# A change to a kernel

A Trainium2 kernel in raw Bass. Each change is traced through the code before it is run; then its result is given, and at the end why.

## The inputs

From the reference program:

~~~python
kernel_name = 'mk_xattn_seq_d1_seqx_r8_9db978'
~~~

The reference program's inputs, by name, type and shape:

~~~text
x: float32 [8, 56, 256]
ctx_2048: float32 [8, 1500, 256]
L0_xattn_ln1_scale: float32 [256]
L0_xattn_ln1_offset: float32 [256]
L0_xattn_wq1: float32 [256, 2048]
L0_xattn_bq1: float32 [2048]
L0_xattn_wk1: float32 [256, 2048]
L0_xattn_bk1: float32 [2048]
L0_xattn_wv1: float32 [256, 2048]
L0_xattn_bv1: float32 [2048]
L0_xattn_wo1: float32 [2048, 256]
L0_xattn_bo1: float32 [256]
L0_xattn_bias_k1: float32 [1, 1, 16, 128]
L0_xattn_bias_v1: float32 [1, 1, 16, 128]
L0_xattn_ln2_scale: float32 [256]
L0_xattn_ln2_offset: float32 [256]
L0_xattn_wq2: float32 [256, 2048]
L0_xattn_bq2: float32 [2048]
L0_xattn_wk2: float32 [256, 2048]
L0_xattn_bk2: float32 [2048]
L0_xattn_wv2: float32 [256, 2048]
L0_xattn_bv2: float32 [2048]
L0_xattn_wo2: float32 [2048, 256]
L0_xattn_bo2: float32 [256]
L0_xattn_bias_k2: float32 [1, 1, 16, 128]
L0_xattn_bias_v2: float32 [1, 1, 16, 128]
L0_xattn_ln_mlp_scale: float32 [256]
L0_xattn_ln_mlp_offset: float32 [256]
L0_xattn_w_fc1: float32 [256, 1024]
L0_xattn_b_fc1: float32 [1024]
L0_xattn_w_fc2: float32 [1024, 256]
L0_xattn_b_fc2: float32 [256]
~~~

## The kernel

This version passes the check below. Parts that the changes do not touch are left out, as marked.

~~~python
import concourse.bass as bass
from concourse import mybir
from contextlib import ExitStack
F32 = mybir.dt.float32
F32R = mybir.dt.float32r
ALU = mybir.AluOpType
ACT = mybir.ActivationFunctionType
X = mybir.AxisListType.X
ds = bass.ds
LAYERS, B, Q, D, H, K, T, F = 2, 8, 56, 256, 16, 128, 1500, 1024
P = 128
DC = D // P
ROWS = B * Q
RG = 4
RGP = ROWS // RG
FLAT = Q * H
TILES = FLAT // P
# ... lines 18 to 23 stand in the diff
PT_COLS = T // PIECES
BANK = 512
HALVES = 2
GT = (4, 3)
GROUPS = B * HALVES
STEPS = HALVES * NCT
LAYER_STEPS = B * STEPS
SUB_LAG, PV_LAG = 14, 17
RING = 4
NAT_STEPS = (9, 13, 17, 21)
TR_STEPS = (18, 22, 26, 30)
SPLIT_NEXT, SPLIT_SECOND = (12, 15), (0, 4)
EARLY = NT - GT[1]
NAT_W = 2 * D + 2
# ... lines 38 to 42 left out
HI, LO = 0, 1
TERMS = ((HI, HI), (HI, LO), (LO, HI))
COL_LN = 0
COL_BQ = COL_LN + 3 * 2 * DC
COL_BV = COL_BQ + LAYERS * H
COL_B1 = COL_BV + LAYERS * H
N_COLS = COL_B1 + FT
# ... lines 50 to 58 stand in the diff
        def sb(name, shape, dtype):
            size = 4
            for n in shape[1:]:
                size *= n
            at = place_at[0]
            place_at[0] += (size + 31) // 32 * 32
            return nc.alloc_sbuf_tensor_at(name, shape, dtype, offset=at)
        def sem(name):
            return stack.enter_context(nc.semaphore(name))
        qt_at = place_at[0]
        qt = sb("qt", [P, DC, B, FLAT], F32)
        nat_stage = sb("nat_stage", [CT, PCT, D], F32)
        tr_stage = sb("tr_stage", [P, DC, PT_COLS], F32)
        xres = sb("xres", [RGP, RG, D], F32)
        ident = sb("ident", [P, P], F32)
# ... lines 74 to 92 stand in the diff
        minus_half = sb("minus_half", [RGP, RG], F32)
        ln_y = sb("ln_y", [RGP, RG], F32)
        ln_t = sb("ln_t", [RGP, RG], F32)
# ... lines 96 to 98 left out
        dk_first = sb("dk_first", [P, 4 * K], F32)
        g_prod = [sb(f"g_prod{s}", [P, DC, K], F32) for s in range(2)]
        act_ready = sb("act_ready", [P, 1], F32)
# ... lines 102 to 117 stand in the diff
        place_at[0] = at_slots0
        w_raw = [sb(f"w_raw{u}", [P, 2 * D], F32) for u in range(4)]
        w = [sb(f"w{u}", [P, 2, 2 * D], F32R) for u in range(4)]
# ... lines 121 to 123 left out
        lb_rows = sb("lb_rows", [H, ROWS], F32)
# ... lines 125 to 148 left out
        psum = stack.enter_context(nc.psum_tensor("psum", [P, 8 * BANK], F32))
        bank = [psum[:, i * BANK:(i + 1) * BANK] for i in range(8)]
# ... lines 151 to 153 left out
        NB_BANK, MT_BANK, OT_BANK = bank[6], bank[7], bank[7]
        OT_LAST = bank[1]
        PICK_BANK, LB_BANK, IDLE_BANK = bank[2], bank[4], bank[1]
        LN_BANK = [bank[7], bank[2]]
# ... lines 158 to 160 left out
        Y_BANK = [bank[3], bank[4], bank[6], bank[5]]
        zeroed, filled = sem("zeroed"), sem("filled")
        x_in = [sem(f"x_in{g}") for g in range(RG)]
        tables_in, consts_in, bo_in = sem("tables_in"), sem("consts_in"), sem("bo_in")
        setup_step = sem("setup_step")
        cq_step, cq_ready, dv_ready = sem("cq_step"), sem("cq_ready"), sem("dv_ready")
        nat_in, tr_in = sem("nat_in"), sem("tr_in")
        nat_hi, nat_lo, tr_hi, tr_lo = sem("nat_hi"), sem("nat_lo"), sem("tr_hi"), sem("tr_lo")
        w_in = [sem(f"w_in{u}") for u in range(4)]
        w_hi, w_lo, w_used = sem("w_hi"), sem("w_lo"), sem("w_used")
        hrow_in, vrow_in = sem("hrow_in"), sem("vrow_in")
        dk_ready, dk_written = sem("dk_ready"), sem("dk_written")
        dk_first_in, dk_rest_in = sem("dk_first_in"), sem("dk_rest_in")
        gp_ready, gp_used = sem("gp_ready"), sem("gp_used")
        ln_stats, ln_aggr, ln_chain, ln_pow = sem("ln_stats"), sem("ln_aggr"), sem("ln_chain"), sem("ln_pow")
        xn_ready, xt_mm = sem("xn_ready"), sem("xt_mm")
# ... lines 177 to 191 stand in the diff
        dv80_step, p80_hi, p80_lo = sem("dv80_step"), sem("p80_hi"), sem("p80_lo")
        pm_ready, oth_early, oth_hi, oth_lo = sem("pm_ready"), sem("oth_early"), sem("oth_hi"), sem("oth_lo")
        c_mm, c_hi, c_lo, g32_ready = sem("c_mm"), sem("c_hi"), sem("c_lo"), sem("g32_ready")
# ... lines 195 to 210 stand in the diff
        def start(eng, name):
            for counter in started_by[name]:
                eng.sem_inc(counter, INIT)
        qt_flat = qt[:].rearrange("p c b f -> p c (b f)")
        def head_rows_of(h):
            return qt[:].rearrange("p c b (t h e) -> p c (b t) h e", h=H, e=TQ)[:, :, :, ds(h, 1)].rearrange(
                "p c n a e -> p c n (a e)")
        def by_tile(ap):
            return ap.rearrange("p c (n e) -> p c n e", e=TQ)
# ... lines 220 to 231 stand in the diff
            nat = ctx[0:CT, ds(p * (PCT * NAT_W) + N_TR, PCT * NAT_W)].rearrange("p (t d) -> p t d", t=PCT)
# ... lines 233 to 245 stand in the diff
            return i, h, c
        def tiles_of(b, h):
            return ds(b * TILES + h * GT[0], GT[h])
        block = stack.enter_context(nc.Block())
        @block.sync
        def _(sp):
            def load_weight(job, u, products):
                sp.wait_ge(w_lo, INIT + job - 3)
                settle(sp)
                if products is not None:
                    sp.wait_ge(gp_ready, INIT + products)
                    settle(sp)
                sp.dma_start(w_raw[u][:], weights[ds(job, 1)].rearrange("a p n -> (a p) n")).then_inc(w_in[u], 16)
            def load_bias(m):
                sp.wait_ge(xb_ready, INIT + m * RG)
# ... lines 261 to 266 left out
            def load_nat(batch, n, p):
                sp.wait_ge(nat_lo, INIT + n)
                settle(sp)
                sp.dma_start(nat_stage[:], ctx_nat[ds(batch, 1), ds(p, 1)].rearrange(
                    "a b t c d -> (a b t) c d")).then_inc(nat_in, 16)
            def load_tr(batch, n, p):
                sp.wait_ge(tr_lo, INIT + n)
# ... lines 274 to 276 left out
            sp.dma_start(hrow[:], head_rows).then_inc(hrow_in, 16)
            for g in range(RG):
                sp.dma_start(xres[:, g], x_rows[:, g]).then_inc(x_in[g], 16)
            sp.dma_start(ident[:], ident_in).then_inc(tables_in, 16)
            sp.dma_start(col[:], cols).then_inc(tables_in, 16)
            sp.wait_ge(dk_ready, INIT + 1)
            sp.dma_start(dk_rows.rearrange("l (h k) -> h l k", h=H), hdiff[:]).then_inc(dk_written, 16)
            sp.wait_ge(zeroed, INIT + 1)
            for g in range(3):
                sp.dma_start(vrow[32 * g:32 * g + H], value_rows).then_inc(vrow_in, 16)
            for u in range(2, 4):
# ... lines 288 to 294 stand in the diff
                sp.wait_ge(c_mm, INIT + l * H)
                settle(sp)
                sp.dma_start(dk_rest[:], dk_rows[l:l + 1, 4 * K:H * K].rearrange(
                    "a n -> (a n)").partition_broadcast(P)).then_inc(dk_rest_in, 16)
                with sp.Fori(0, QUADS - 1) as quad:
                    for u in range(4):
                        load_weight(l * JOBS + quad * 4 + (u + 4), u, l * H + quad * 4 + (u + 1))
                        if u == 0:
                            load_nat(0, l * (B * PIECES) + quad, quad)
                        if u == 2:
# ... lines 305 to 322 stand in the diff
                batch_loads(0, True, False)
                with sp.Fori(1, B - 1) as b:
                    batch_loads(b, False, False)
                batch_loads(B - 1, False, True)
                sp.wait_ge(pt_lo, INIT + l * LAYER_STEPS + (LAYER_STEPS - NCT))
                settle(sp)
                for u in range(4):
                    load_weight(l * JOBS + (H + u), u, l * H + (H - 3 + u))
                with sp.Fori(0, QUADS) as quad:
# ... lines 332 to 341 left out
        def _(pool):
# ... lines 343 to 353 left out
            def tr_part_lo(n, p):
                hi_part, lo_part = piece_views(p)[2:]
                pool.wait_ge(tr_hi, INIT + n + 1)
                settle(pool)
                nc.gpsimd.tensor_tensor(lo_part, tr_stage[:], as_f32(hi_part), ALU.subtract).then_inc(tr_lo, 1)
            def split_q(b, h, half, n):
                src = qt_flat[:, half, ds(b * FLAT + h * GT[0] * P, GT[h] * P)]
                nc.gpsimd.tensor_copy(qs[h][:, HI, half], src).then_inc(qs_hi, 1)
                pool.wait_ge(qs_hi, INIT + n + 1)
                settle(pool)
                nc.gpsimd.tensor_tensor(qs[h][:, LO, half], src, as_f32(qs[h][:, HI, half]),
                                        ALU.subtract).then_inc(qs_lo, 1)
            def norm(m):
                pool.wait_ge(ln_chain, INIT + m * LN_CHAIN + 1)
                settle(pool)
                nc.gpsimd.tensor_tensor(ln_y[:], ln_v[:], minus_half[:], ALU.pow).then_inc(ln_pow, 1)
# ... lines 370 to 378 stand in the diff
            for u in range(2):
                weight_lo(u, u)
            pool.wait_ge(h_lo, INIT + DC)
            for u in range(2, 4):
                weight_lo(u, u)
            for l in range(LAYERS):
                with pool.Fori(0, QUADS - 1) as quad:
                    for u in range(4):
                        weight_lo(l * JOBS + quad * 4 + (u + 4), u)
                        if u == 1:
                            nat_part_lo(l * (B * PIECES) + quad, quad)
                    tr_part_lo(l * (B * PIECES) + quad, quad)
                nat_part_lo(l * (B * PIECES) + PIECES - 1, PIECES - 1)
                tr_part_lo(l * (B * PIECES) + PIECES - 1, PIECES - 1)
# ... lines 393 to 399 stand in the diff
                    for k in range(STEPS):
                        i, h, c = lagging(k, SUB_LAG)
                        if i >= 0 or not first:
                            weights_lo(b, i, h, c)
                        if k in SPLIT_SECOND:
                            half = SPLIT_SECOND.index(k)
                            if half == 0:
                                pool.wait_ge(s_mm, INIT + l * LAYER_STEPS + b * STEPS + 1)
                                settle(pool)
# ... lines 409 to 418 left out
                        if k in SPLIT_NEXT and not last:
                            half = SPLIT_NEXT.index(k)
# ... lines 421 to 470 left out
        def _(pe):
            mm = nc.tensor.matmul
# ... lines 473 to 475 left out
            def norm_transposes(m):
                for g in range(RG):
                    pe.wait_ge(xn_ready, INIT + m * RG + g + 1)
                    settle(pe)
                    for c in range(DC):
                        last = nc.tensor.transpose(LN_BANK[c][:, g * RGP:(g + 1) * RGP],
# ... lines 482 to 484 left out
            def first_queries(m, n, job):
# ... lines 486 to 497 left out
                for c in range(DC):
                    pe.wait_ge(h_lo, INIT + m * DC + c + 1)
                    for u in range(2):
                        last = term(u, HI, LO, c)
# ... lines 502 to 507 left out
            def project(out_bank, u, moving, ready, more):
                for m, terms in ((HI, (HI, LO)), (LO, (HI,))):
                    counter, value, step = ready[m]
                    for c in range(DC):
                        if c == 0 or step:
                            pe.wait_ge(counter, value + c * step)
                        for a in terms:
                            last = mm(out_bank, w[u][:, a, c * P:(c + 1) * P], moving(m, c),
# ... lines 516 to 519 left out
            def queries(u, n, job):
                pe.wait_ge(w_lo, INIT + job + 1)
                pe.wait_ge(q_lo, INIT + n - 3)
                project(Q_BANK[u][:, 0:ROWS], u, lambda m, c: ht[:, m, c, :], h_ready(l), False).then_inc(q_mm, 1)
            def carried_queries(u, n):
                bank_of = QP_BANK[u % 2]
                pe.wait_ge(qp_out, INIT + 2 * (n - 1))
                pe.wait_ge(q_lo, INIT + n + 1)
                for c in range(DC):
                    for a, m in TERMS:
                        last = mm(bank_of[c][:, 0:ROWS], w[u][:, a, D + c * P:D + (c + 1) * P], qh[u][:, m, :],
                                  start=(a, m) == (HI, HI), stop=(a, m) == (LO, HI))
                    last.then_inc(qp_mm if c == 0 else w_used, 1)
# ... lines 533 to 556 stand in the diff
                          skip_group_check=True)
            def context_transposes(j0, j1, out_bank):
                n = j1 - j0
                for half in range(DC):
                    for j in range(j0, j1):
                        at = (half * n + (j - j0)) * P
                        last = nc.tensor.transpose(out_bank[:, at:at + P], on[:, j, half * P:(half + 1) * P], ident[:])
                last.then_inc(ot_mm, 1)
# ... lines 565 to 585 left out
            def row_group(u, g, first, last_head):
                rows = slice(g * RGP, (g + 1) * RGP)
                for a, m in TERMS:
                    last = mm(Y_BANK[g][0:RGP, 0:D], cs[u][:, a, rows], w[u][:, m, D:2 * D],
                              start=first and (a, m) == (HI, HI), stop=last_head and (a, m) == (LO, HI))
                return last
            def output_rows(u, n, first):
                pe.wait_ge(c_lo, INIT + n + 1)
                for g in range(RG):
                    last = row_group(u, g, first, False)
                last.then_inc(w_used, 1)
            def last_output_rows(n):
# ... lines 598 to 603 left out
                for g in range(2, RG):
                    row_group(2, g, False, False)
                    last = row_group(3, g, False, True)
# ... lines 607 to 622 left out
            pe.wait_ge(tables_in, 16 * N_TABLES)
            norm_transposes(0)
            keep_busy(4)
            for l in range(LAYERS):
                def extra_logits():
                    pe.wait_ge(gp_used, INIT + (l + 1) * H)
                    settle(pe)
                    pe.wait_ge(q_lo, INIT + (l + 1) * H)
                    for c in range(DC):
                        last = mm(LB_BANK[0:H, 0:ROWS], g_cols[:, c, :], ht32[:, c, :],
                                  start=(c == 0), stop=(c == DC - 1))
                    last.then_inc(lb_mm, 1)
                def query_quad(quad, first_quad, last_quad):
                    for u in range(4):
# ... lines 637 to 644 stand in the diff
                query_quad(0, True, False)
# ... lines 646 to 661 stand in the diff
                        pe.wait_ge(nat_lo, INIT + l * (B * PIECES) + b * PIECES + (i // STEPS) * PIECES + c // PCT + 1)
                    pe.wait_ge(pt_lo, INIT + l * LAYER_STEPS + b * STEPS + (i + 1))
                    for j in range(GT[h]):
                        if c == 0 and out_banks is O_LAST and j < 2:
                            pe.wait_ge(copied, INIT + (l + 1) * LAYER_STEPS)
                        elif c == 0 and out_banks is O_LAST:
                            pe.wait_ge(on_act, INIT + (l + 1) * (2 * GROUPS) - 3)
                        elif c == 0 and j in (0, 2):
                            pe.wait_ge(on_act, INIT + l * (2 * GROUPS) + b * 4 + (i // NCT) * 2 + j // 2 - 1)
                        elif c == 0 and j == 1:
                            pe.wait_ge(on_dve, INIT + l * (3 * B) + b * 3 + (i // STEPS) * 3 + h)
                        last = weighted_context(h, c, j, out_banks[j])
                    last.then_inc(pv_mm, 1)
                def group_transposes(b, h, pair, out_bank):
# ... lines 676 to 679 left out
                    else:
                        pe.wait_ge(ot_out, INIT + done + 1)
                    context_transposes(2 * pair, min(2 * pair + 2, GT[h]), out_bank)
                def batch_steps(b, first, tail):
                    for k in range(PV_LAG if tail else STEPS):
                        h, c = divmod(k, NCT)
                        before = (b - 1 if h == 0 else b, 1 - h)
                        group = l * GROUPS + b * 2 + h
                        if not tail:
                            pe.wait_ge(copied, INIT + l * LAYER_STEPS + b * STEPS + (k - 1))
                            if c == 0 and not (first and h == 0):
                                pe.wait_ge(qs_lo, INIT + l * (2 * GROUPS - 2) + b * 4 + 2 * h)
                            if h == 0 and c % PCT == 0 and not first:
                                pe.wait_ge(tr_lo, INIT + l * (B * PIECES) + b * PIECES + c // PCT + 1)
# ... lines 694 to 699 stand in the diff
                        if i >= 0 or not first:
                            group_contexts(b, i, ph, pc, O_LAST if tail and ph else O_BANK)
                        if c == 1 and (h == 1 or not first) and k < NCT + (0 if tail else 2):
                            pe.wait_ge(max_ready, INIT + group)
                            pe.wait_ge(sub_done, INIT + (group - 1) * NCT)
                            spread_max(1 - h)
                        if c in (6, 8) and not first:
                            if c == 6:
                                pe.wait_ge(max_ready, INIT + group)
# ... lines 709 to 713 left out
                pe.wait_ge(on_act, INIT + (l + 1) * (2 * GROUPS) - 2)
                pe.wait_ge(on_dve, INIT + (l + 1) * (3 * B) - 1)
                residual(l)
                pe.wait_ge(on_act, INIT + (l + 1) * (2 * GROUPS) - 1)
                pe.wait_ge(on_dve, INIT + (l + 1) * (3 * B))
# ... lines 719 to 724 stand in the diff
                    last = mm(PICK_BANK[0:EXTRA, j * NT:(j + 1) * NT], pick[:, j, :], pn_extra[:],
                              start=(j == 0), stop=True, skip_group_check=True)
                last.then_inc(pn_picked, 1)
# ... lines 728 to 741 left out
        def _(act):
            go = nc.scalar.activation
# ... lines 744 to 747 left out
            def norm(m):
                at = m * (2 * DC) + COL_LN
# ... lines 750 to 759 left out
            act.wait_ge(tables_in, 16 * N_TABLES)
            for u in range(4):
                act.wait_ge(w_in[u], 16)
                go(w[u][:, HI, :], w_raw[u][:], ACT.Copy).then_inc(w_hi, 1)
                if u == 1:
                    norm(0)
            for l in range(LAYERS):
                def query_hi(u, h):
                    act.wait_ge(q_mm, INIT + l * H + h + 1)
                    go(qh[u][:, HI, :], Q_BANK[u][:, 0:ROWS], ACT.Identity,
                       bias=col[:, ds(l * H + h + COL_BQ, 1)]).then_inc(q_hi, 1)
                def query_quad(quad, last_quad):
                    for u in range(4):
# ... lines 773 to 778 stand in the diff
                                act.wait_ge(w_used, INIT + l * JOBS + h + 1)
                            go(head_rows_of(h)[:, c], QP_BANK[u % 2][c][:, 0:ROWS].rearrange("p (n e) -> p n e", e=TQ),
                               ACT.Copy, scale=SCALE).then_inc(qp_out, 1)
                        if not last_quad:
                            weight_hi(l * JOBS + quad * 4 + (u + 4), u, l * 8 + quad + 1)
                query_hi(0, 0)
                with act.Fori(0, QUADS - 1) as quad:
# ... lines 786 to 802 stand in the diff
                def transposed_context(b, h, pair):
                    j0, j1 = 2 * pair, min(2 * pair + 2, GT[h])
                    act.wait_ge(ot_mm, INIT + l * (2 * GROUPS) + b * 4 + (2 * h + pair + 1))
                    go(qt_flat[:, :, ds(b * FLAT + (h * GT[0] + j0) * P, (j1 - j0) * P)],
                       OT_BANK[:, 0:DC * (j1 - j0) * P].rearrange("p (c r) -> p c r", c=DC),
                       ACT.Copy).then_inc(ot_out, 1)
                def batch_steps(b, first, tail):
                    for k in range(PV_LAG if tail else STEPS):
                        h, c = divmod(k, NCT)
                        group = l * GROUPS + b * 2 + h
                        if c == 5 and not first:
                            normalized(b - 1, h, O_BANK)
                        i, ph, pc = lagging(k, SUB_LAG)
# ... lines 816 to 830 stand in the diff
                            weight_hi(l * JOBS + H, 0, l * 8 + 4)
                batch_steps(0, True, False)
                with act.Fori(1, B) as b:
                    batch_steps(b, False, False)
                batch_steps(B, False, True)
                act.wait_ge(ot_out, INIT + (l + 1) * (2 * GROUPS) - 2)
                for s in range(2):
                    go(by_tile(oth[s][:, HI])[:, :, 0:EARLY], head_rows_of(s)[:, :, 0:EARLY],
                       ACT.Copy).then_inc(oth_early, 1)
# ... lines 840 to 842 left out
                act.wait_ge(ot_mm, INIT + (l + 1) * (2 * GROUPS) - 1)
# ... lines 844 to 890 left out
        def _(dve):
# ... lines 892 to 899 left out
            def norm(m, while_waiting):
# ... lines 901 to 916 left out
                for c in (1, 0):
# ... lines 918 to 920 left out
                    at = m * (2 * DC) + (COL_LN + c)
# ... lines 922 to 983 left out
            for l in range(LAYERS):
# ... lines 985 to 988 left out
                def query_quad(quad, first_quad, last_quad):
                    for u in range(4):
# ... lines 991 to 1000 left out
                        if u == 3:
                            tr_part_hi(l * (B * PIECES) + quad, quad)
# ... lines 1003 to 1007 left out
                        key_bias_product(l, u, u, 0, True)
                dve.wait_ge(dk_rest_in, l * 16 + 16)
                query_quad(0, True, False)
# ... lines 1011 to 1032 stand in the diff
                    if c == 1:
                        dve.wait_ge(copied, INIT + l * LAYER_STEPS + b * STEPS + k)
# ... lines 1035 to 1072 stand in the diff
                    for k in range(PV_LAG if tail else STEPS):
                        h, c = divmod(k, NCT)
                        if c == 5 and not first:
                            normalized(b - 1, h, O_BANK)
                        i, ph, pc = lagging(k, SUB_LAG)
                        if (i >= 0 or not first) and not (tail and i >= 0):
                            shifted(b, i, ph, pc)
                        if c >= 1 and not tail:
# ... lines 1081 to 1083 left out
                        if k in NAT_STEPS and not first and not tail:
                            p = NAT_STEPS.index(k)
                            dve.wait_ge(pv_mm, scored - STEPS + NCT + PCT * (p + 1))
# ... lines 1087 to 1151 left out
def kernel(**inputs):
# ... lines 1153 to 1161 left out
        return np.concatenate([first, second], axis=2)
# ... lines 1163 to 1170 left out
    bias_k, bias_v = both("bias_k").reshape(LAYERS, H, K), both("bias_v").reshape(LAYERS, H, K)
    bk, bv, bq = (both(n).reshape(LAYERS, H, K) for n in ("bk", "bv", "bq"))
    ctx_in = a["ctx_2048"]
    mask = np.zeros((EXTRA, H), np.float32)
    for g in range(3):
        mask[32 * g:32 * g + H] = np.eye(H, dtype=np.float32)
    pick = np.zeros((P, TQ, EXTRA), np.float32)
# ... lines 1178 to 1185 stand in the diff
        "ctx_tr": ctx_in.reshape(B, PIECES, PT_COLS, DC, P).transpose(0, 1, 4, 3, 2),
        "weights": np.concatenate(tiles),
        "cols": cols,
        "out_bias": np.stack([a["bo1"], a["bo2"], a["b_fc2"]]),
        "head_rows": np.stack([bias_k, bk, bq]).transpose(2, 0, 1, 3),
        "value_rows": np.stack([bias_v, bv]).transpose(2, 0, 1, 3),
# ... lines 1192 to 1204 stand in the diff
~~~

## The check

Each version is built for the chip and then run in the instruction-level simulator with its race detector on. The run must end, and the outputs must be finite and agree with the reference within bounds. A version can fail by a data race, a semaphore race, a deadlock, NaN or inf, wrong values, a read of memory that it has not written, or a refusal by the build. The simulator fills memory that was never written with NaN and refuses most reads of bytes that still belong to an earlier tile. The race detector takes semaphore waits and drains, with what follows from them, as order. Queue order serves between TensorE's matmuls and transposes, except in the row-tile case below; on another engine it does not order a compute instruction's write after an earlier compute instruction's read, whatever the distance. It also counts as data races, when nothing orders them, two engines on one PSUM bank and 32-partition quadrant, reads included; two matmuls from different row tiles of one tiling mode into one bank and quadrant; and two Pool instructions in which different Q7 cores both read or both write the same 16 partitions, the cores being counted from each operand's start partition. A wait on an engine's compute instruction covers its earlier compute instructions. Most reads of SBUF or PSUM bytes last written under another tensor's name are refused, padding included.

## Change 1, to the kernel above

~~~diff
--- before.py
+++ after.py
@@ -18,6 +18,7 @@
 TQ = P // H
 NT = B * TILES
 CT = 125
+XT = CT + 1
 NCT = T // CT
 PIECES = 4
 PCT = NCT // PIECES
@@ -50,9 +51,9 @@
 INIT = 4
 LN_CHAIN = 4
 EXTRA = 80
-SPREAD = TQ - 1
+LAST_HEAD = (H - 1) * TQ
 def build(nc, x_rows, ctx_nat, ctx_tr, weights, cols, out_bias, head_rows, value_rows,
-          ident_in, mask_in, pick_in, spread_in, dk_rows, out):
+          ident_in, mask_in, pick_in, dk_rows, lb_flat, out):
     stack = ExitStack()
     with stack:
         place_at = [(nc.sbuf_base + 63) // 64 * 64]
@@ -74,19 +75,14 @@
         filler = sb("filler", [P, P], F32)
         col = sb("col", [P, N_COLS], F32)
         bo = sb("bo", [RGP, D], F32)
-        lb = sb("lb", [P, NT], F32)
-        p_extra = sb("p_extra", [P, NT], F32)
-        den = sb("den", [P, NT], F32)
         rden = sb("rden", [P, NT], F32)
         pn_extra = sb("pn_extra", [P, NT], F32)
-        mx_part = sb("mx_part", [P, GT[0]], F32)
         mx_group = sb("mx_group", [P, GT[0]], F32)
         g_cols = sb("g_cols", [P, DC, H], F32)
         cq = sb("cq", [H, LAYERS], F32)
         dv = sb("dv", [EXTRA, LAYERS, K], F32)
         mask = sb("mask", [EXTRA, H], F32)
         pick = sb("pick", [P, TQ, EXTRA], F32)
-        spread = sb("spread", [H, SPREAD + P], F32)
         ln_stat = sb("ln_stat", [RGP, RG, 6], F32)
         ln_mv = sb("ln_mv", [RGP, RG, 2], F32)
         ln_v = sb("ln_v", [RGP, RG], F32)
@@ -102,16 +98,16 @@
         N_TR, N_NAT = DC * 2 * T, NCT * NAT_W
         ctx = sb("ctx", [P, N_TR + N_NAT], F32R)
         at_slots0 = place_at[0]
-        slots = [sb("slots0", [CT, NCT, GT[0] * P], F32)]
+        slots = [sb("slots0", [XT, NCT, GT[0] * P], F32)]
         at_slots1 = place_at[0]
-        slots.append(sb("slots1", [CT, NCT, GT[1] * P], F32))
+        slots.append(sb("slots1", [XT, NCT, GT[1] * P], F32))
         at_qs = place_at[0]
         qs = [sb("qs0", [P, 2, DC, GT[0] * P], F32R)]
         at_qs1 = place_at[0]
         qs.append(sb("qs1", [P, 2, DC, GT[1] * P], F32R))
         at_max = place_at[0]
-        t_max = [sb(f"t_max{h}", [CT, GT[h] * P], F32) for h in range(HALVES)]
-        pt = sb("pt", [CT, 2, RING, GT[0] * P], F32R)
+        t_max = [sb(f"t_max{h}", [XT, GT[h] * P], F32) for h in range(HALVES)]
+        pt = sb("pt", [XT, 2, RING, GT[0] * P], F32R)
         on = sb("on", [P, GT[0], D], F32)
         end = place_at[0]
         assert end <= nc.sbuf_usable_end, (end, nc.sbuf_usable_end)
@@ -177,15 +173,16 @@
         h32_ready, h_hi, h_lo = sem("h32_ready"), sem("h_hi"), sem("h_lo")
         q_mm, q_hi, q_lo = sem("q_mm"), sem("q_hi"), sem("q_lo")
         qp_mm, qp_out = sem("qp_mm"), sem("qp_out")
-        lb_mm, lb_rows_ready, lb_spread, lb_ready = (
-            sem("lb_mm"), sem("lb_rows_ready"), sem("lb_spread"), sem("lb_ready"))
+        lb_mm, lb_rows_ready, lb_written = sem("lb_mm"), sem("lb_rows_ready"), sem("lb_written")
+        slot_row_in = [sem(f"slot_row_in{h}") for h in range(HALVES)]
+        max_row_in = [sem(f"max_row_in{h}") for h in range(HALVES)]
         qs_hi, qs_lo = sem("qs_hi"), sem("qs_lo")
         first_qs_hi, first_qs_lo = sem("first_qs_hi"), sem("first_qs_lo")
+        most_qs_hi = sem("most_qs_hi")
         s_mm, copied, max_done = sem("s_mm"), sem("copied"), sem("max_done")
-        mt_mm, mt_reduced, max_ready, nb_mm = sem("mt_mm"), sem("mt_reduced"), sem("max_ready"), sem("nb_mm")
-        px_ready, pe_done = sem("px_ready"), sem("pe_done")
+        mt_mm, max_ready, nb_mm = sem("mt_mm"), sem("max_ready"), sem("nb_mm")
         sub_done, exp_done, pt_lo, pv_mm = sem("sub_done"), sem("exp_done"), sem("pt_lo"), sem("pv_mm")
-        den_ready, rden_ready, pn_ready = sem("den_ready"), sem("rden_ready"), sem("pn_ready")
+        rden_ready, pn_ready = sem("rden_ready"), sem("pn_ready")
         on_act, on_dve = sem("on_act"), sem("on_dve")
         ot_mm, ot_out, ot_last = sem("ot_mm"), sem("ot_out"), sem("ot_last")
         pn_picked = sem("pn_picked")
@@ -195,16 +192,16 @@
         y_mm, xb_ready, saved, x_ready = sem("y_mm"), sem("xb_ready"), sem("saved"), sem("x_ready")
         out_written = sem("out_written")
         settled = sem("settled")
-        N_TABLES, N_CONSTS = 2, 3
+        N_TABLES, N_CONSTS = 2, 2
         def settle(eng):
             eng.sem_inc(settled, 1)
         started_by = {
-            "pe": [w_used, xt_mm, q_mm, qp_mm, lb_mm, lb_spread, s_mm, mt_mm, nb_mm, pv_mm, ot_mm, pn_picked, c_mm, y_mm],
-            "act": [saved, w_hi, h_hi, q_hi, qp_out, first_qs_hi, copied, exp_done, pe_done, on_act, ot_out,
+            "pe": [w_used, xt_mm, q_mm, qp_mm, lb_mm, s_mm, mt_mm, nb_mm, pv_mm, ot_mm, pn_picked, c_mm, y_mm],
+            "act": [saved, w_hi, h_hi, q_hi, qp_out, most_qs_hi, first_qs_hi, copied, exp_done, on_act, ot_out,
                     p80_hi, oth_early, oth_hi, c_hi, g32_ready],
             "dve": [filled, x_ready, ln_stats, ln_aggr, ln_chain, xn_ready, h32_ready, h_lo, dk_ready, cq_step, cq_ready,
-                    dv_ready, gp_ready, gp_used, q_lo, first_qs_lo, lb_rows_ready, nat_hi, tr_hi, lb_ready, max_done,
-                    mt_reduced, max_ready, px_ready, sub_done, den_ready, rden_ready, pn_ready, on_dve, ot_last, p80_lo,
+                    dv_ready, gp_ready, gp_used, q_lo, first_qs_lo, lb_rows_ready, nat_hi, tr_hi, max_done,
+                    max_ready, sub_done, rden_ready, pn_ready, on_dve, ot_last, p80_lo,
                     oth_lo, c_lo, xb_ready],
             "pool": [zeroed, setup_step, nat_lo, tr_lo, w_lo, ln_pow, qs_hi, qs_lo, pt_lo, dv80_step, pm_ready],
         }
@@ -220,12 +217,14 @@
         def ctx_tr_chunk(half, part, c):
             at = (half * 2 + part) * T + c * CT
             return ctx[:, at:at + CT]
+        def keys_of(c):
+            return XT if c == 0 else CT
         def ctx_nat_hi(c):
             at = N_TR + c * NAT_W
-            return ctx[0:CT, at:at + D + 2]
+            return ctx[0:keys_of(c), at:at + D + 2]
         def ctx_nat_lo(c):
             at = N_TR + c * NAT_W + D + 2
-            return ctx[0:CT, at:at + D]
+            return ctx[0:keys_of(c), at:at + D]
         def as_f32(ap):
             return ap.bitcast(F32)
         def piece_views(p):
@@ -233,13 +232,19 @@
             tr = ctx[:, 0:N_TR].rearrange("p (c h t) -> p c h t", c=DC, h=2)[:, :, :, ds(p * PT_COLS, PT_COLS)]
             return nat[:, :, 0:D], nat[:, :, D + 2:NAT_W], tr[:, :, HI], tr[:, :, LO]
         def slot(h, c):
-            return slots[h][:, c, :]
+            return slots[h][0:CT, c, :]
+        def logits(h, c):
+            return slots[h][0:keys_of(c), c, :]
         def split_weights(h, part, c):
-            return pt[:, part, c % RING, 0:GT[h] * P]
+            return pt[0:keys_of(c), part, c % RING, 0:GT[h] * P]
         def scores(h, k):
             return S_BANK[k % 2][0:CT, 0:GT[h] * P]
-        def shift(h):
-            return NB_BANK[0:CT, 0:GT[h] * P]
+        def shift(h, c):
+            return NB_BANK[0:keys_of(c), 0:GT[h] * P]
+        def most_heads(ap):
+            return ap.rearrange("p (n r) -> p n r", r=P)[:, :, 0:LAST_HEAD]
+        def last_head(ap):
+            return ap.rearrange("p c (n r) -> p c n r", r=P)[:, :, :, LAST_HEAD:P]
         def lagging(k, lag):
             i = k - lag
             h, c = divmod(i % STEPS, NCT)
@@ -288,7 +293,6 @@
                 sp.dma_start(w_raw[u][:], weights[u]).then_inc(w_in[u], 16)
             sp.dma_start(mask[:], mask_in).then_inc(consts_in, 16)
             sp.dma_start(pick[:], pick_in).then_inc(consts_in, 16)
-            sp.dma_start(spread[:], spread_in).then_inc(consts_in, 16)
             sp.wait_ge(dk_written, 16)
             load_dk_first(0)
             for l in range(LAYERS):
@@ -305,18 +309,41 @@
                             load_tr(0, l * (B * PIECES) + quad, quad)
                 load_nat(0, l * (B * PIECES) + PIECES - 1, PIECES - 1)
                 load_tr(0, l * (B * PIECES) + PIECES - 1, PIECES - 1)
+                def extra_row(b, h):
+                    return lb_flat[l:l + 1, ds(b * FLAT + h * GT[0] * P, GT[h] * P)]
+                def load_extra(b, h, first):
+                    if not first:
+                        sp.wait_ge(mt_mm, INIT + l * GROUPS + b * 2 + (h - 1))
+                        settle(sp)
+                    sp.dma_start(t_max[h][CT:XT, :], extra_row(b, h)).then_inc(max_row_in[h], 16)
+                    if not first:
+                        sp.wait_ge(pt_lo, INIT + l * LAYER_STEPS + b * STEPS + (h * NCT - STEPS + 1))
+                        settle(sp)
+                    sp.dma_start(slots[h][CT:XT, 0, :], extra_row(b, h)).then_inc(slot_row_in[h], 16)
                 def batch_loads(b, first, last):
                     nat, tr = l * (B * PIECES) + b * PIECES, l * (B * PIECES) + b * PIECES + PIECES
+                    if not first:
+                        load_extra(b, 1, False)
                     if not last:
                         load_tr(b + 1, tr, 0)
                     if not first:
-                        for p in range(1, PIECES):
+                        for p in range(1, PIECES - 1):
                             load_nat(b, nat + p, p)
+                    if not last:
+                        load_extra(b + 1, 0, False)
+                    if not first:
+                        load_nat(b, nat + PIECES - 1, PIECES - 1)
                     if not last:
                         load_tr(b + 1, tr + 1, 1)
                         load_nat(b + 1, nat + PIECES, 0)
                         for p in range(2, PIECES):
                             load_tr(b + 1, tr + p, p)
+                sp.wait_ge(lb_rows_ready, INIT + l + 1)
+                sp.dma_start(lb_flat[l:l + 1, :].rearrange("a (n h e) -> (a h) n e", h=H, e=TQ),
+                             lb_rows[:].rearrange("h (n e) -> h n e", e=TQ)).then_inc(lb_written, 16)
+                sp.wait_ge(lb_written, l * 16 + 16)
+                for h in range(HALVES):
+                    load_extra(0, h, True)
                 load_bias(l)
                 if l + 1 < LAYERS:
                     load_dk_first(l + 1)
@@ -370,9 +397,17 @@
             start(pool, "pool")
             nc.gpsimd.memset(vrow[:], 0.0).then_inc(zeroed, 1)
             nc.gpsimd.memset(minus_half[:], -0.5).then_inc(setup_step, 1)
-            nat_ones = ctx[0:CT, N_TR:N_TR + N_NAT].rearrange("p (t d) -> p t d", t=NCT)[:, :, D:D + 2]
-            nc.gpsimd.memset(as_f32(nat_ones), 1.0).then_inc(setup_step, 1)
+            nat = as_f32(ctx[:, N_TR:N_TR + N_NAT]).rearrange("p (t d) -> p t d", t=NCT)
+            pool.wait_ge(setup_step, INIT + 1)
+            settle(pool)
+            nc.gpsimd.memset(nat[96:P, 0, :], 0.0).then_inc(setup_step, 1)
             pool.wait_ge(setup_step, INIT + 2)
+            settle(pool)
+            nc.gpsimd.memset(nat[:, :, D:D + 2], 1.0).then_inc(setup_step, 1)
+            pool.wait_ge(setup_step, INIT + 3)
+            settle(pool)
+            nc.gpsimd.memset(nat[0:CT, :, D + 1], 0.0).then_inc(setup_step, 1)
+            pool.wait_ge(setup_step, INIT + 4)
             settle(pool)
             norm(0)
             pool.wait_ge(xn_ready, INIT + RG)
@@ -393,7 +428,7 @@
                 def weights_lo(b, i, h, c):
                     pool.wait_ge(exp_done, INIT + l * LAYER_STEPS + b * STEPS + (i + 1))
                     settle(pool)
-                    nc.gpsimd.tensor_tensor(split_weights(h, LO, c), slot(h, c),
+                    nc.gpsimd.tensor_tensor(split_weights(h, LO, c), logits(h, c),
                                             as_f32(split_weights(h, HI, c)), ALU.subtract).then_inc(pt_lo, 1)
                 def batch_steps(b, first, last):
                     pieces = l * (B * PIECES) + b * PIECES
@@ -533,24 +568,26 @@
             def score_chunk(h, c, k, first_of=None):
                 R = GT[h] * P
                 terms = [(half, a, m) for half in range(DC) for a, m in TERMS]
+                if first_of is not None:
+                    terms = [(half, a, m) for m in (HI, LO) for half in range(DC) for a in (HI, LO)[:2 - m]]
                 for half, a, m in terms:
-                    if first_of is not None and (a, m) == TERMS[0]:
-                        pe.wait_ge(first_qs_lo, INIT + first_of * DC + half + 1)
+                    if first_of is not None and (half, a) == (0, HI):
+                        pe.wait_ge(first_qs_lo if m else first_qs_hi, INIT + first_of + 1)
                     last = mm(scores(h, k), ctx_tr_chunk(half, a, c), qs[h][:, m, half, 0:R],
                               start=(half, a, m) == terms[0], stop=(half, a, m) == terms[-1])
                 last.then_inc(s_mm, 1)
             def max_transposes(h):
                 for j in range(GT[h]):
-                    last = nc.tensor.transpose(MT_BANK[:, j * CT:(j + 1) * CT], t_max[h][:, j * P:(j + 1) * P],
-                                               ident[0:CT, 0:CT])
+                    last = nc.tensor.transpose(MT_BANK[:, j * XT:(j + 1) * XT], t_max[h][:, j * P:(j + 1) * P],
+                                               ident[0:XT, 0:XT])
                 last.then_inc(mt_mm, 1)
             def spread_max(h):
                 for j in range(GT[h]):
-                    last = nc.tensor.transpose(NB_BANK[0:CT, j * P:(j + 1) * P],
-                                               mx_group[:, j:j + 1].to_broadcast([P, CT]), ident[:])
+                    last = nc.tensor.transpose(NB_BANK[0:XT, j * P:(j + 1) * P],
+                                               mx_group[:, j:j + 1].to_broadcast([P, XT]), ident[:])
                 last.then_inc(nb_mm, 1)
             def weighted_context(h, c, j, out_bank):
-                hi, lo = (pt[:, a, c % RING, j * P:(j + 1) * P] for a in (HI, LO))
+                hi, lo = (split_weights(h, a, c)[:, j * P:(j + 1) * P] for a in (HI, LO))
                 mm(out_bank[:, 0:D + 2], hi, ctx_nat_hi(c), start=(c == 0), stop=False, skip_group_check=True)
                 mm(out_bank[:, 0:D], hi, ctx_nat_lo(c), start=False, stop=False, skip_group_check=True)
                 return mm(out_bank[:, 0:D + 2], lo, ctx_nat_hi(c), start=False, stop=(c == NCT - 1),
@@ -637,8 +674,6 @@
                         ahead = u + 2 if first_quad and u == 0 else u + 1
                         if not (last_quad and u == 3) and not (first_quad and u == 1):
                             queries(ahead % 4, l * H + quad * 4 + ahead, l * JOBS + quad * 4 + ahead)
-                        if last_quad and u == 3:
-                            extra_logits()
                         carried_queries(u, l * H + quad * 4 + u)
                 first_queries(l, l * H, l * JOBS)
                 pe.wait_ge(saved, INIT + l * RG)
@@ -646,16 +681,7 @@
                 with pe.Fori(1, QUADS - 1) as quad:
                     query_quad(quad, False, False)
                 query_quad(QUADS - 1, False, True)
-                pe.wait_ge(consts_in, 16 * N_CONSTS)
-                pe.wait_ge(lb_rows_ready, INIT + l + 1)
-                pe.wait_ge(qp_out, INIT + l * (2 * H) + 2 * (H - 1))
-                settle(pe)
-                by_query = lb_rows[:].rearrange("h (t e) -> h t e", e=TQ)
-                for j in range(TQ):
-                    at = SPREAD - j
-                    last = mm(bank[6][:, 0:NT], spread[:, at:at + P], by_query[:, :, j],
-                              start=(j == 0), stop=(j == TQ - 1))
-                last.then_inc(lb_spread, 1)
+                extra_logits()
                 pe.wait_ge(tr_lo, INIT + l * (B * PIECES) + PIECES)
                 def group_contexts(b, i, h, c, out_banks):
                     if h == 0 and c % PCT == 0:
@@ -694,6 +720,7 @@
                             score_chunk(h, c, k, l if first and k == 0 else None)
                         if c == 0 and (h == 1 or not first) and k < NCT + (0 if tail else 1):
                             pe.wait_ge(max_done, INIT + group * (NCT - 1))
+                            pe.wait_ge(max_row_in[1 - h], (l * B + (b if h else b - 1)) * 16 + 16)
                             pe.wait_ge(ot_out, INIT + group * 2 - 4)
                             max_transposes(1 - h)
                         i, ph, pc = lagging(k, PV_LAG)
@@ -719,6 +746,7 @@
                 context_transposes(0, 2, OT_BANK)
                 pe.wait_ge(on_act, INIT + (l + 1) * (2 * GROUPS))
                 context_transposes(2, GT[1], OT_LAST)
+                pe.wait_ge(consts_in, 16 * N_CONSTS)
                 pe.wait_ge(pn_ready, INIT + (l + 1) * GROUPS)
                 settle(pe)
                 for j in range(TQ):
@@ -773,6 +801,12 @@
                         h = quad * 4 + u
                         if not (last_quad and u == 3):
                             query_hi((u + 1) % 4, quad * 4 + (u + 1))
+                        if last_quad and u == 3:
+                            act.wait_ge(qp_out, INIT + l * (2 * H) + 2 * (H - 1))
+                            act.wait_ge(gp_used, INIT + (l + 1) * H)
+                            for half in range(DC):
+                                go(most_heads(qs[0][:, HI, half]), most_heads(qt_flat[:, half, 0:GT[0] * P]),
+                                   ACT.Copy).then_inc(most_qs_hi, 1)
                         act.wait_ge(qp_mm, INIT + l * H + h + 1)
                         for c in range(DC):
                             if c == 1:
@@ -786,17 +820,14 @@
                     query_quad(quad, False)
                 query_quad(QUADS - 1, True)
                 act.wait_ge(qp_out, INIT + (l + 1) * (2 * H))
-                act.wait_ge(gp_used, INIT + (l + 1) * H)
-                for half in range(DC):
-                    go(qs[0][:, HI, half], qt_flat[:, half, 0:GT[0] * P], ACT.Copy).then_inc(first_qs_hi, 1)
-                act.wait_ge(lb_ready, INIT + l + 1)
+                go(last_head(qs[0][:, HI]), last_head(qt_flat[:, :, 0:GT[0] * P]), ACT.Copy).then_inc(first_qs_hi, 1)
                 def weights_hi(b, i, h, c):
                     act.wait_ge(sub_done, INIT + l * LAYER_STEPS + b * STEPS + (i + 1))
                     act.wait_ge(pv_mm, INIT + l * LAYER_STEPS + b * STEPS + (i + 1 - RING))
-                    go(split_weights(h, HI, c), slot(h, c), ACT.Exp)
-                    go(slot(h, c), slot(h, c), ACT.Exp).then_inc(exp_done, 1)
+                    go(split_weights(h, HI, c), logits(h, c), ACT.Exp)
+                    go(logits(h, c), logits(h, c), ACT.Exp).then_inc(exp_done, 1)
                 def normalized(b, h, out_banks):
-                    act.wait_ge(rden_ready, INIT + l * GROUPS + b * 2 + (h + 1))
+                    act.wait_ge(pn_ready, INIT + l * GROUPS + b * 2 + (h + 1))
                     for j in range(0, GT[h], 2):
                         go(on[:, j], out_banks[j][:, 0:D], ACT.Copy,
                            scale=rden[:, ds(b * TILES + (h * GT[0] + j), 1)]).then_inc(on_act, 1)
@@ -816,15 +847,13 @@
                         if (i >= 0 or not first) and not (tail and i >= 0):
                             weights_hi(b, i, ph, pc)
                         if not tail:
+                            if first and k == NCT:
+                                act.wait_ge(lb_written, l * 16 + 16)
                             if c == 0:
                                 act.wait_ge(s_mm, INIT + l * LAYER_STEPS + b * STEPS + (k + 1))
                             else:
                                 act.wait_ge(max_done, INIT + group * (NCT - 1) + c)
                             go(slot(h, c), scores(h, k), ACT.Copy).then_inc(copied, 1)
-                        if c == 1 and (h == 1 or not first) and not (tail and h == 1):
-                            act.wait_ge(px_ready, INIT + group)
-                            at = tiles_of(b - 1 if h == 0 else b, 1 - h)
-                            go(p_extra[:, at], p_extra[:, at], ACT.Exp).then_inc(pe_done, 1)
                         if c in (6, 8) and not first and not (tail and h == 1):
                             transposed_context(b - 1, h, c // 2 - 3)
                         if tail and k == 11:
@@ -1011,22 +1040,23 @@
                 with dve.Fori(1, QUADS - 1) as quad:
                     query_quad(quad, False, False)
                 query_quad(QUADS - 1, False, True)
+                for half in range(DC):
+                    dve.wait_ge(most_qs_hi, INIT + l * DC + half + 1)
+                    V.tensor_tensor(most_heads(qs[0][:, LO, half]), most_heads(qt_flat[:, half, 0:GT[0] * P]),
+                                    most_heads(as_f32(qs[0][:, HI, half])), ALU.subtract)
+                dve.wait_ge(first_qs_hi, INIT + l + 1)
+                V.tensor_tensor(last_head(qs[0][:, LO]), last_head(qt_flat[:, :, 0:GT[0] * P]),
+                                last_head(as_f32(qs[0][:, HI])), ALU.subtract).then_inc(first_qs_lo, 1)
                 dve.wait_ge(lb_mm, INIT + l + 1)
                 dve.wait_ge(cq_ready, INIT + 1)
                 V.tensor_scalar(lb_rows[:], LB_BANK[0:H, 0:ROWS], cq[:, ds(l, 1)], SCALE,
                                 ALU.add, ALU.mult).then_inc(lb_rows_ready, 1)
-                for half in range(DC):
-                    dve.wait_ge(first_qs_hi, INIT + l * DC + half + 1)
-                    V.tensor_tensor(qs[0][:, LO, half], qt_flat[:, half, 0:GT[0] * P], as_f32(qs[0][:, HI, half]),
-                                    ALU.subtract).then_inc(first_qs_lo, 1)
-                dve.wait_ge(lb_spread, INIT + l + 1)
-                V.tensor_copy(lb[:], bank[6][:, 0:NT]).then_inc(lb_ready, 1)
-                dve.wait_ge(lb_ready, INIT + l + 1)
                 def shifted(b, i, h, c):
                     if c == 0:
                         dve.wait_ge(copied, INIT + l * LAYER_STEPS + b * STEPS + (i + NCT))
+                        dve.wait_ge(slot_row_in[h], (l * B + b) * 16 + (i // STEPS + 1) * 16)
                         dve.wait_ge(nb_mm, INIT + l * GROUPS + b * 2 + (i // NCT + 1))
-                    V.tensor_tensor(slot(h, c), slot(h, c), shift(h), ALU.subtract).then_inc(sub_done, 1)
+                    V.tensor_tensor(logits(h, c), logits(h, c), shift(h, c), ALU.subtract).then_inc(sub_done, 1)
                 def chunk_max(b, k, h, c):
                     done = (l * GROUPS + b * 2 + h) * (NCT - 1)
                     dve.wait_ge(s_mm, INIT + l * LAYER_STEPS + b * STEPS + (k + 1))
@@ -1035,38 +1065,28 @@
                         before = slot(h, 0)
                     else:
                         dve.wait_ge(max_done, INIT + done + (c - 1))
-                        before = t_max[h][:]
-                    V.tensor_tensor(t_max[h][:], scores(h, k), before, ALU.max).then_inc(max_done, 1)
+                        before = t_max[h][0:CT]
+                    V.tensor_tensor(t_max[h][0:CT], scores(h, k), before, ALU.max).then_inc(max_done, 1)
                 def group_max(b, h):
                     group = l * GROUPS + b * 2 + h
                     n = GT[h]
                     dve.wait_ge(mt_mm, INIT + group + 1)
-                    V.tensor_reduce(mx_part[:, 0:n], MT_BANK[:, 0:n * CT].rearrange("p (j t) -> p j t", j=n),
-                                    X, ALU.max).then_inc(mt_reduced, 1)
-                    dve.wait_ge(mt_reduced, INIT + group + 1)
-                    V.tensor_tensor(mx_group[:, 0:n], mx_part[:, 0:n], lb[:, tiles_of(b, h)],
-                                    ALU.max).then_inc(max_ready, 1)
-                    dve.wait_ge(max_ready, INIT + group + 1)
-                    V.tensor_tensor(p_extra[:, tiles_of(b, h)], lb[:, tiles_of(b, h)], mx_group[:, 0:n],
-                                    ALU.subtract).then_inc(px_ready, 1)
+                    V.tensor_reduce(mx_group[:, 0:n], MT_BANK[:, 0:n * XT].rearrange("p (j t) -> p j t", j=n),
+                                    X, ALU.max).then_inc(max_ready, 1)
                 def normalized(b, h, out_banks):
                     group = l * GROUPS + b * 2 + h
                     at, n = tiles_of(b, h), GT[h]
                     dve.wait_ge(pv_mm, INIT + (group + 1) * NCT)
-                    dve.wait_ge(pe_done, INIT + group + 1)
                     first_bank = 0 if out_banks is O_LAST else 2
                     sums = psum[:, first_bank * BANK:(first_bank + n) * BANK].rearrange(
-                        "p (j w) -> p j w", j=n)[:, :, D:D + 1]
-                    V.tensor_tensor(den[:, at], sums.rearrange("p j a -> p (j a)"), p_extra[:, at],
-                                    ALU.add).then_inc(den_ready, 1)
-                    dve.wait_ge(den_ready, INIT + group + 1)
-                    V.reciprocal(rden[:, at], den[:, at]).then_inc(rden_ready, 1)
+                        "p (j w) -> p w j", j=n)
+                    V.reciprocal(rden[:, at], sums[:, D]).then_inc(rden_ready, 1)
                     dve.wait_ge(rden_ready, INIT + group + 1)
+                    V.tensor_tensor(pn_extra[:, at], sums[:, D + 1], rden[:, at], ALU.mult).then_inc(pn_ready, 1)
                     dve.wait_ge(ot_mm, INIT + group * 2)
                     for j in range(1, n, 2):
                         V.tensor_scalar(on[:, j], out_banks[j][:, 0:D], rden[:, ds(b * TILES + (h * GT[0] + j), 1)],
                                         None, ALU.mult).then_inc(on_dve, 1)
-                    V.tensor_tensor(pn_extra[:, at], p_extra[:, at], rden[:, at], ALU.mult).then_inc(pn_ready, 1)
                 def batch_steps(b, first, last, tail):
                     pieces = l * (B * PIECES) + b * PIECES
                     scored = INIT + l * LAYER_STEPS + b * STEPS
@@ -1178,8 +1198,6 @@
     for j in range(TQ):
         for g in range(3):
             pick[j::TQ, j, 32 * g:32 * g + H] = np.eye(H, dtype=np.float32)
-    spread = np.zeros((H, SPREAD + P), np.float32)
-    spread[:, SPREAD::TQ] = np.eye(H, dtype=np.float32)
     arrays = {
         "x_rows": a["x"].reshape(RG, RGP, D).transpose(1, 0, 2),
         "ctx_nat": ctx_in.reshape(B, PIECES, PCT, CT, D).transpose(0, 1, 3, 2, 4),
@@ -1192,13 +1210,13 @@
         "ident_in": np.eye(P, dtype=np.float32),
         "mask_in": mask,
         "pick_in": pick,
-        "spread_in": spread,
     }
     arrays = {k: np.ascontiguousarray(v) for k, v in arrays.items()}
     nc = bacc.Bacc("TRN2", target_bir_lowering=False, num_devices=1)
     aps = {k: nc.dram_tensor(k, v.shape, F32, kind="ExternalInput").ap() for k, v in arrays.items()}
     out = nc.dram_tensor("out_rows", (RGP, RG, D), F32, kind="ExternalOutput").ap()
     dk_rows = nc.dram_tensor("dk_rows", (LAYERS, H * K), F32, kind="Internal").ap()
-    build(nc, **aps, dk_rows=dk_rows, out=out)
+    lb_flat = nc.dram_tensor("lb_flat", (LAYERS, NT * P), F32, kind="Internal").ap()
+    build(nc, **aps, dk_rows=dk_rows, lb_flat=lb_flat, out=out)
     got = run(nc, [arrays], core_ids=[0]).results[0]["out_rows"]
     return got.transpose(1, 0, 2).reshape(B, Q, D)
~~~

### Trace

1. Hunks in order:
   - XT=126; LAST_HEAD=120; DRAM `lb_flat` replaces `spread_in`.
   - `lb`, `p_extra`, `den`, `mx_part`, `spread` go; slots, `t_max`, `pt` get 126 partitions.
   - Semaphores: `lb_written`, `slot_row_in`, `max_row_in`, `most_qs_hi` arrive; six others go; N_CONSTS=2.
   - Views `keys_of`, `logits`, `shift(h, c)`, `most_heads`, `last_head`.
   - SP: the `lb_rows` store, `load_extra`, a new order in `batch_loads`.
   - Pool: memsets of `nat`; `weights_lo` over `logits`.
   - PE: first score order, 126-wide transposes, `extra_logits` moved, `max_row_in` wait, `consts_in` moved.
   - ACT: first split in two parts, `lb_written` wait, `pn_ready` wait, extra Exp removed.
   - DVE: first LO split, `shifted`, `chunk_max`, `group_max`, `normalized`.
   - Host: `lb_flat` tensor, no spread.

2. Values of the extra key. Chunk 0, partition 125 of `nat`: `memset(nat[96:P, 0, :], 0.0)` zeroes it, columns D:D+2 become 1, and `nat[0:CT, :, D + 1]` returns to 0. So row 125 has value zero, D=1, D+1=1; rows 0..124 have D=1, D+1=0. Column D then sums all weights plus the extra one, and D+1 holds only the extra weight, HI and LO both, since both matmuls take D+2 columns. This equals the old `den` and `p_extra`.

3. Can the zeroing of rows 96..124 hit nat pieces already written? DVE writes them in `query_quad`. Pool's `norm(0)` comes after `wait_ge(setup_step, INIT + 4)`, and the normalized rows behind every query need its `ln_pow`. Increments 1..4 match four memsets, each waited on, so overlapping Pool writes are ordered. The start partition 96 with 32 rows is regular.

4. `lb_flat` layout: lb_rows column n*8+e, head h, goes to n*128+h*8+e, with n 0..55, so 7168 = NT*P. `extra_row(b, h)` reads b*896+h*512, length 512 or 384, the same order as qt. DRAM write before read: `wait_ge(lb_written, l*16 + 16)`, 16 then 32. `a` has size one in "(a h)", as in the nat load's grouping.

5. Extra-row waits. `load_extra(1,0)`: mt_mm at INIT+1, group (0,0) transposed; pt_lo at INIT+1, chunk 0 of it consumed. `load_extra(3,1)`: mt_mm at INIT+6, group index 5 = (2,1); pt_lo at 72-11=61 = 2*24+13, chunk 0 of (2,1). `load_extra(7,1)`: mt_mm 14, pt_lo 157 = 6*24+13. All name the last reader of the row replaced.
   Consumers: `shifted` has i=0 → (b+1)*16; i=-12 → b*16, batch b-1; tail b=8 → 128 for layer 0, which load (7,1) reaches. PE: h=1 wants (b+1)*16, h=0 wants b*16. Each counter has one load in flight, since the next waits for the consumer.

6. Does SP's order deadlock? In a middle batch, DVE takes tr2 at k=2, tr3 at 6, nat0..2 at 9, 13, 17, tr0 at 18, nat3 at 21, tr1 at 22. SP issues extra(b,1) (needs k=2), tr0, nat1, nat2, extra(b+1,0) (needs mt_mm at k=12 and pt_lo at k=14), nat3 (after nat2's split at 17), tr1. Nothing behind a wait is needed earlier than that wait resolves. In batch 0, extra(1,0) needs k=14 and tr1 is used at 22. No cycle.

7. Overlap of setup tensors. w_raw and w take 8192+16384=24576 bytes, exactly slots0, and `lb_rows` comes after them; its exact place is left out. ACT's copy into slots1 at k=12 waits for `lb_written`, and SP's row loads wait for it as well. `lb_rows_ready` follows lb_mm, and lb_mm now follows `carried_queries`, so PE's reads of w, qh and ht32 are over before those loads. DVE's `chunk_max` writes t_max after its own lb_mm wait.
   The early `most_heads` copy writes qs[0] while `carried_queries` for head 15 may still read qh[3]. ACT waits `gp_used` first; whether qh or ht32 lies under qs0 is in left-out lines, and nothing printed shows it.

8. First split. At u==3 qp_out is INIT+30, so heads 0..14 are in qt, columns 0..119 of each tile; the rest comes after INIT+32. PE's terms are (0,HI,HI),(0,LO,HI),(1,HI,HI),(1,LO,HI),(0,HI,LO),(1,HI,LO); it waits `first_qs_hi` INIT+l+1 at the first and `first_qs_lo` INIT+l+1 at the fifth. One increment each per layer, and a wait on an engine's compute instruction covers its earlier compute instructions. start and stop fall on the list's ends. [P,2,4,8] has three free dimensions, within the three-dimensional operands that the Trainium skill's page on DVE scalar operands gives for tensor_tensor.

9. Does `extra_logits` in bank 4 after `carried_queries` collide with ACT's evacuation? Formerly it ran before head 15's carried queries, with head 14's evacuation unconfirmed and DVE's read of bank 4 still pending; a passing kernel could not have had bank 4 among either QP pair. `q_lo` frees the Q banks. PE's later PV write to bank 4 waits on pt_lo, which leads through exp_done and sub_done to a DVE instruction behind the lb_rows read. Closed despite the removed `lb_rows_ready` wait on PE.

10. PSUM widths: 4*126=504 of 512 columns; the skill's PSUM page limits an output to one 2 KiB bank. mx_group is rewritten only after the next mt_mm, behind the previous `spread_max` in PE order. `max_ready` is now the reduce itself, so the wait at c==6 still frees bank 7.

11. `normalized`: `sums[:, D]` and `sums[:, D + 1]` are strided PSUM reads, one PSUM input per instruction. ACT now waits `pn_ready`, after both DVE reads, so the two engines do not meet on banks 2 and 4. PE's reuse waits on_act and on_dve, both later than `pn_ready`. rden is read after `rden_ready`.

12. Space: per-partition sizes do not grow. Names: row 125 of t_max and of slots is written by DMA under those names, pt's by ACT, before the reads. `pick` is covered by `consts_in` 32.

13. Forecast: no fault follows from the printed lines. The riskiest new access is the row-125 DMA into slots and t_max, closed by the pt_lo and mt_mm waits with `slot_row_in` and `max_row_in`; some risk stays with the early write of qs[0] over hidden aliases. A pass is expected.

Verdict before the run: it passes the check (chance of passing: 77 in 100).

### Result

The version passed the check. It also gave the right result on a Trainium2 chip.

## Why change 1 passed

A near version failed with a data race:

~~~text
RaceCondition: Serialization hazard (Pool instruction with Q7 core 6 writing SBUF partitions 96-111 then Pool instruction with Q7 core 0 writing SBUF partitions 96-111): the earlier instruction is Pool instruction #6 and engine Pool is only synchronized with Pool instructions through #4 when the current instruction issues; two Q7 cores both reading, or both writing, the same 16 SBUF partitions at the same time can corrupt data and hang the Pool engine (seen on trn2 hardware). Make the Pool engine wait for the earlier instruction's completion before it issues the current one.
Earlier instruction:
[cut]
~~~

From that version to this one:

~~~diff
--- before.py
+++ after.py
@@ -399,4 +399,6 @@
             nc.gpsimd.memset(minus_half[:], -0.5).then_inc(setup_step, 1)
             nat = as_f32(ctx[:, N_TR:N_TR + N_NAT]).rearrange("p (t d) -> p t d", t=NCT)
+            pool.wait_ge(setup_step, INIT + 1)
+            settle(pool)
             nc.gpsimd.memset(nat[96:P, 0, :], 0.0).then_inc(setup_step, 1)
             pool.wait_ge(setup_step, INIT + 2)
~~~

The easiest place to break was the Pool memset `nat[96:P, 0, :]`. Its operand starts at partition 96, so cores are counted from there: core 0 writes partitions 96-111. The preceding `memset(minus_half[:], -0.5)` covers `RGP` = 448/4 = 112 partitions from 0, so its core 6 writes 96-111. The two touch different bytes but the same 16 partitions through different cores.

The line that keeps it right is `pool.wait_ge(setup_step, INIT + 1)`: the `minus_half` memset makes that increment, so it and `vrow`'s memset before it have completed. `INIT + 2` then protects the next memset, `nat[:, :, D:D + 2]`, which starts at 0 and puts core 6 on 96-111 again.

The near version lacks exactly the `INIT + 1` wait and its settle. Its message names core 6, then core 0, writing 96-111, with Pool synchronized only through #4 while the earlier instruction is #6; #6 is likely the `minus_half` memset. The rule comes from the message, which says the hazard was seen on trn2 hardware. The near version on a chip: not run.

The trace in hindsight. Step 3 held the deciding line, with half the reason: "each waited on, so overlapping Pool writes are ordered" covers the `nat` memsets, but `minus_half` and `nat` share no bytes. What needed the `INIT + 1` wait was cores 6 and 0 on partitions 96-111; "regular" for start 96 passed over that.

Step 12 is false in "pt's by ACT": ACT writes only the HI part; row 125 of LO is written by Pool in `weights_lo`, before PE's `pt_lo` wait.

Other numbers recount: 61, 157, 24576, 504, 7168. Step 7 (aliases under qs[0], place of `lb_rows`) and step 9 (banks of the QP pairs) rested on left-out lines; the pass settles both for the simulator, and the chip run gave the right result.

To carry over. When a change adds a Pool instruction whose operand starts at a partition other than 0, count the Q7 cores from that start and check for a wait between it and each neighbouring Pool instruction on the same 16 partitions, even where no bytes overlap.
